# A change to a kernel

A Trainium2 kernel in raw Bass for eight cores. Each change is traced through the code before it is run; then its result is given, and at the end why.

## The inputs

From the reference program:

~~~python
kernel_name = 'mk_sandwich_d1_jaxref_1024_85deba'
def setup_inputs(seed: int = 0):
    np.random.seed(seed)
    _w = jnp.asarray
    def _L0_attn_setup():
        import jax, jax.numpy as jnp
        import numpy as np
        B, S, D = (4, 2048, 1024)
        KD, VD = (1024, 1024)
        key = jax.random.key(seed)
        ks = jax.random.split(key, 9)
        sc_in = 1.0 / np.sqrt(D)
        sc_v = 1.0 / np.sqrt(VD)
        return {'x': jax.random.normal(ks[0], (B, S, D), dtype=jnp.float32), 'Wq': jax.random.normal(ks[1], (KD, D), dtype=jnp.float32) * sc_in, 'bq': jax.random.normal(ks[2], (KD,), dtype=jnp.float32) * 0.01, 'Wk': jax.random.normal(ks[3], (KD, D), dtype=jnp.float32) * sc_in, 'bk': jax.random.normal(ks[4], (KD,), dtype=jnp.float32) * 0.01, 'Wv': jax.random.normal(ks[5], (VD, D), dtype=jnp.float32) * sc_in, 'bv': jax.random.normal(ks[6], (VD,), dtype=jnp.float32) * 0.01, 'Wo': jax.random.normal(ks[7], (D, VD), dtype=jnp.float32) * sc_v, 'bo': jax.random.normal(ks[8], (D,), dtype=jnp.float32) * 0.01}
    _L0_attn_in = _L0_attn_setup()
    def _L0_ffn_setup():
        import jax, jax.numpy as jnp
        import numpy as np
        INT4_QMAX = 7.0
        def simulate_quantize_int4(w):
            scale = jnp.max(jnp.abs(w)) / INT4_QMAX
            q = jnp.clip(jnp.round(w / scale), -8.0, 7.0)
            return q * scale
        key = jax.random.key(seed)
        k_x, k_w, k_bias, k_a, k_b = jax.random.split(key, 5)
        d_in, features, rank = (1024, 1024, 16)
        x = jax.random.normal(k_x, (4, 8192, d_in), dtype=jnp.float32)
        kernel = jax.random.normal(k_w, (d_in, features), dtype=jnp.float32)
        bias = jax.random.normal(k_bias, (features,), dtype=jnp.float32)
        a = jax.random.normal(k_a, (d_in, rank), dtype=jnp.float32) * (1.0 / np.sqrt(d_in))
        b = jax.random.normal(k_b, (rank, features), dtype=jnp.float32) * 0.01
        return {'x': x, 'kernel': kernel, 'bias': bias, 'a': a, 'b': b}
    _L0_ffn_in = _L0_ffn_setup()
    _d = {
        "L0_attn_x": _L0_attn_in["x"],
        "L0_attn_Wq": _L0_attn_in["Wq"],
        "L0_attn_bq": _L0_attn_in["bq"],
        "L0_attn_Wk": _L0_attn_in["Wk"],
        "L0_attn_bk": _L0_attn_in["bk"],
        "L0_attn_Wv": _L0_attn_in["Wv"],
        "L0_attn_bv": _L0_attn_in["bv"],
        "L0_attn_Wo": _L0_attn_in["Wo"],
        "L0_attn_bo": _L0_attn_in["bo"],
        "L0_ffn_kernel": _L0_ffn_in["kernel"],
        "L0_ffn_bias": _L0_ffn_in["bias"],
        "L0_ffn_a": _L0_ffn_in["a"],
        "L0_ffn_b": _L0_ffn_in["b"],
    }
    _x0 = _d["L0_attn_x"]
    _d["L0_attn_x"] = jax.random.normal(jax.random.fold_in(jax.random.key(seed), 1), (16, 4096, 1024), dtype=_x0.dtype)
    del _x0
    return _d
~~~

## The kernel

This version passes the check below. Parts that the changes do not touch are left out, as marked.

~~~python
import numpy as np
from contextlib import ExitStack
import concourse.bass as bass
import concourse.mybir as mybir
from concourse.bass_utils import run_bass_kernel_spmd
F32 = mybir.dt.float32
BF16 = mybir.dt.bfloat16
AF = mybir.ActivationFunctionType
ALU = mybir.AluOpType
AX = mybir.AxisListType
D = 1024
SEQ = 4096
NSEQ = 2
EPS = 1e-5
NEGBIG = -1.0e30
# ... lines 16 to 86 left out
BORD = [(0, t) for t in (19, 31, 10, 30, 0, 29, 11, 28, 1, 27, 12, 26, 2, 25, 13, 24, 3, 23, 14, 22, 4, 21, 9, 20, 5, 18, 8, 17,
# ... lines 88 to 99 left out
def pieces(i):
    n = BORD[i][1] + 1
    return [(0, n)] if n <= 12 else [(0, n // 2), (n // 2, n)]
NB = len(BORD)
NPC = [len(pieces(i)) for i in range(NB)]
CP = [sum(NPC[:i]) for i in range(NB + 1)]
NCH = [(t + 4) // 4 for _, t in BORD]
CS = [sum(NCH[:i]) for i in range(NB + 1)]
# ... lines 108 to 114 left out
        elif st[0] in ("N", "V"):
# ... lines 116 to 118 left out
PNUM = {k: n for n, k in enumerate(PUSE)}
def build_nc():
    nc = bass.Bass("TRN2", target_bir_lowering=False, dynamic_dma_scratch_size=1024)
    x_in = nc.dram_tensor("x", [NSEQ, SEQ, D], F32, kind="ExternalInput").ap()
# ... lines 123 to 132 stand in the diff
    h_scr = nc.dram_tensor("h_scr", [8, 128, 4096], BF16, kind="Internal").ap()
    v_scr = nc.dram_tensor("v_scr", [8, 128, 4096], BF16, kind="Internal").ap()
# ... lines 135 to 142 stand in the diff
            return ec(nc.sbuf_tensor(name, [parts, cols], dt))
        def over(name, cols, dt):
            with nc.sbuf_tensor(name, [128, cols], dt) as t:
                pass
            return t
        with nc.sbuf_tensor("wqb", [128, 8192], BF16) as wqb, nc.sbuf_tensor("wkb", [128, 8192], BF16) as wkb:
            pass
        with nc.sbuf_tensor("wvb", [128, 8192], BF16) as wvb, nc.sbuf_tensor("hP2", [128, 4096], BF16) as hP2:
            pass
        with nc.sbuf_tensor("under_xe", [128, 16384], BF16), nc.sbuf_tensor("xe", [128, 4096], F32) as xe:
            pass
        with nc.sbuf_tensor("fbst", [128, 1024], F32) as fbst:
            pass
        hT = sb("hT", 8 * 4096, BF16)
        wst = over("wst", 16384, F32)
        V = sb("V", 8 * 4096, BF16)
        woTb = over("woTb", 8192, BF16)
        W = sb("W", 8192, BF16)
        with nc.sbuf_tensor("M", [128, 8192], BF16) as M:
            with nc.sbuf_tensor("hP", [128, 4096], BF16) as hP, nc.sbuf_tensor("bkB", [128, 1024], BF16) as bkB, \
                    nc.sbuf_tensor("bvB", [128, 1024], BF16) as bvB, nc.sbuf_tensor("bqb", [128, 8], BF16) as bqb:
                pass
            with nc.sbuf_tensor("N", [128, 8192], BF16) as N, nc.sbuf_tensor("Gst", [128, 4096], BF16) as Gst, \
                    nc.sbuf_tensor("u", [128, 1024], F32) as u, nc.sbuf_tensor("h", [128, 3072], BF16) as h:
                pass
        SA = sb("SA", 4096, F32)
        P = sb("P", 4096, BF16)
        PT = sb("PT", 2 * 4096, BF16)
# ... lines 171 to 188 stand in the diff
        g0 = sb("g0", 9, F32)
# ... lines 190 to 196 stand in the diff
            with nc.psum_tensor(name, [128, 1024], BF16) as t:
                pass
            return t
# ... lines 200 to 203 left out
        X0 = ps("X0", 512, F32)
        O = ps("O", 1024, F32)
        with nc.psum_tensor("T2", [128, 1024], BF16) as T2, nc.psum_tensor("T3", [128, 1024], BF16) as T3:
            pass
        F = ps("F", 1024, F32)
        TP = (T0, T1, T2, T3, T0, T2, T3, T0)
        SR, PP = (S0, S1, S2), (O, F)
# ... lines 211 to 218 stand in the diff
            sem(n) for n in ("bias_d", "castq_d", "castk_d", "castv_d", "casto_d", "ones_d"))
        m_d, m_eva, m_evv, u_d, u_ev, gc_d, gc_ev, bo_d, bo_ev, n_d, n_ev = (
            sem(n) for n in ("m_d", "m_eva", "m_evv", "u_d", "u_ev", "gc_d", "gc_ev", "bo_d", "bo_ev", "n_d", "n_ev"))
        x_ld = [sem(f"x_ld{i}") for i in range(4)]
        tp_d, tp_eva, tp_evv, idb_d = sem("tp_d"), sem("tp_eva"), sem("tp_evv"), sem("idb_d")
        xe_ld = [sem(f"xe_ld{i}") for i in range(4)]
        a_bn, a_ag, a_ve, a_r, a_nb, h_d, c_d, c0_d = (
            sem(n) for n in ("a_bn", "a_ag", "a_ve", "a_r", "a_nb", "h_d", "c_d", "c0_d"))
        g_d, g_ev, v_d, v_ev = (sem(n) for n in ("g_d", "g_ev", "v_d", "v_ev"))
        dram_st = [sem(f"dram_st{i}") for i in range(4)]
        hs_st = [sem(f"hs_st{i}") for i in range(8)]
        vs_st = [sem(f"vs_st{i}") for i in range(8)]
        fm_d, fq_d, fs_d, fw_d, fz_d, fb4_d = (sem(n) for n in ("fm_d", "fq_d", "fs_d", "fw_d", "fz_d", "fb4_d"))
        gq_ld = [sem(f"gq_ld{i}") for i in range(3)]
        hl_ld = [sem(f"hl_ld{i}") for i in range(8)]
        vl_ld = [sem(f"vl_ld{i}") for i in range(8)]
        s_d, abs_d, mk_d, mx_d, mm_d, nm_d, exp_d, pv_d = (
# ... lines 236 to 242 stand in the diff
        ol_d, ov_d, xv_d, fv_d, fb_d, fg_d, fr_d, fn_d, z_d, cf_d, y_d = (
            sem(n) for n in ("ol_d", "ov_d", "xv_d", "fv_d", "fb_d", "fg_d", "fr_d", "fn_d", "z_d", "cf_d", "y_d"))
        def pair_free(e, num):
            if num == 0:
                e.wait_ge(m_eva, 7)
                e.wait_ge(m_evv, 7)
                return
            if num == 1:
                e.wait_ge(m_eva, 8)
                e.wait_ge(m_evv, 8)
# ... lines 253 to 259 stand in the diff
                e.wait_ge(n_ev, i + 1)
            else:
                e.wait_ge(v_ev, i + 1)
        def sA(n, lo, hi=None):
            b = (n % 4) * 24
            return stA[:, b + lo:b + (lo + 1 if hi is None else hi)]
        def sB(i, lo, hi=None):
            b = (i % 4) * 64
            return st[:, b + lo:b + (lo + 1 if hi is None else hi)]
        def xs(i):
            return xr[:, (i % 4) * 1024:(i % 4 + 1) * 1024]
        def xa(n):
            return xe[:, (n - 4) * 1024:(n - 3) * 1024] if 4 <= n < 8 else xs(n)
# ... lines 273 to 280 left out
        def part(i, j, hh):
            o = 1024 * (4 * i + 2 * j + hh)
            return wst[:, o:o + 1024]
# ... lines 284 to 289 left out
        def tensor_prog(t):
            def merge(k, c, hh):
                mm = t.matmul(out=MB[c % 4 + 4 * hh], lhsT=wqb[:, k * 1024 + c * 128:k * 1024 + (c + 1) * 128],
# ... lines 293 to 299 stand in the diff
                    merge(k, c, 0)
# ... lines 301 to 306 stand in the diff
                for c in range(4, 8):
                    if k == 0:
                        t.wait_ge(m_evv if c % 2 else m_eva, c // 2 - 1)
                    merge(k, c, 0)
            for c in range(4, 8):
                t.wait_ge(m_evv if c % 2 else m_eva, c // 2 + 1)
                for k in range(8):
# ... lines 314 to 320 stand in the diff
                    t.matmul(out=S0[:, c:c + 1], lhsT=wkb[:, k * 1024 + c * 128:k * 1024 + (c + 1) * 128],
                             rhs=bqb[:, k:k + 1], start=(k == 0), stop=(k == 7))
            for k in range(8):
                mm = t.matmul(out=S0[:, 8:9], lhsT=bkB[:, k * 128:(k + 1) * 128], rhs=bqb[:, k:k + 1],
# ... lines 325 to 339 stand in the diff
                if i + 1 < NB:
                    scores(t, i + 1)
# ... lines 342 to 352 left out
        def first_t(t, n):
            t.wait_ge(h_d, n + 1)
            if n == 0:
                t.wait_ge(idb_d, 1)
                t.wait_ge(m_evv, 6)
            elif n == 1:
                t.wait_ge(m_eva, 6)
            elif n < 4:
                t.wait_ge(m_eva, 8)
                t.wait_ge(m_evv, 8)
            else:
                tp_free(t, (0, 2, 3, 4)[n - 4])
            for dc in range(8):
                mm = t.transpose(out=TP[n][:, dc * 128:(dc + 1) * 128], in_=hs(n)[:, dc * 128:(dc + 1) * 128], identity=identb[:])
            mm.then_inc(tp_d, 1)
        def tensor_a(t, kind, a=0, c=0):
# ... lines 369 to 372 left out
            elif kind == "G":
# ... lines 374 to 392 left out
                for dc in range(8):
                    mm = t.matmul(out=SR[n % 3][:], lhsT=M[:, dc * 1024 + c * 128:dc * 1024 + (c + 1) * 128],
# ... lines 395 to 397 left out
            elif kind == "bo":
# ... lines 399 to 403 left out
                for hh in range(2):
                    for k in range(8):
                        mm = t.matmul(out=PP[num % 2][:, hh * 512:(hh + 1) * 512], lhsT=bvB[:, k * 128:(k + 1) * 128],
# ... lines 407 to 409 left out
            elif kind == "N":
# ... lines 411 to 413 left out
                for k in range(8):
                    for hh in range(2):
                        mm = t.matmul(out=PP[num % 2][:, hh * 512:(hh + 1) * 512],
# ... lines 417 to 420 left out
            elif kind == "V":
# ... lines 422 to 425 left out
                for dc in range(8):
                    if n == 0:
                        t.wait_ge(n_ev, dc + 1)
                    for hh in range(2):
                        mm = t.matmul(out=PP[num % 2][:, hh * 512:(hh + 1) * 512],
# ... lines 431 to 451 left out
        def scores(t, i):
            seq, tile = BORD[i]
            t.wait_ge(gq_ld[i % 3], 16 * (i // 3 + 1))
            for c in range(NCH[i]):
# ... lines 456 to 464 left out
                for dc in range(8):
                    mm = t.matmul(out=SR[(j + 2) % 3][:, 0:wd], lhsT=gq(i)[:, dc * 128:(dc + 1) * 128],
                                  rhs=hT[:, sl * 4096 + dc * 512:sl * 4096 + dc * 512 + wd],
                                  start=(dc == 0), stop=(dc == 7))
                mm.then_inc(s_d, 1)
        def values(t, i):
            seq, tile = BORD[i]
            if i == NB - 1:
                t.wait_ge(z_d, NB - 4)
# ... lines 474 to 477 left out
            for h0, h1 in ((0, 1), (1, 2)) if i == NB - 1 else ((0, 2),):
                for blk in range(tile + 1):
                    for p, (lo, hi) in enumerate(pieces(i)):
# ... lines 481 to 485 left out
                    for hh in range(h0, h1):
                        mm = t.matmul(out=values_pair(i)[:, hh * 512:(hh + 1) * 512],
# ... lines 488 to 490 left out
                mm.then_inc(pv_d, 1)
        def ffn(t, i):
# ... lines 493 to 504 stand in the diff
            elif i == NB - 3:
                t.wait_ge(x1_d, NB - 1)
            elif i == NB - 2:
                t.wait_ge(x1_d, NB)
            elif i == NB - 1:
                t.wait_ge(z_d, NB - 3)
            elif i:
                t.wait_ge(z_d, i)
# ... lines 513 to 516 left out
            for h0, h1 in ((0, 1), (1, 2)) if i == NB - 1 else ((0, 2),):
                for dc in range(8):
                    for hh in range(h0, h1):
                        t.matmul(out=ffn_bank(i, hh), lhsT=h2T[:, o + dc * 128:o + (dc + 1) * 128],
                                 rhs=W[:, dc * 1024 + hh * 512:dc * 1024 + (hh + 1) * 512], start=(dc == 0), stop=False)
                t.wait_ge(xa_ev, i + 1)
                for hh in range(h0, h1):
                    mm = t.matmul(out=ffn_bank(i, hh), lhsT=xaT[:, (i % 2) * 128:(i % 2 + 1) * 128],
                                  rhs=B4[:, hh * 512:(hh + 1) * 512], start=False, stop=True)
                mm.then_inc(ff_d, 1)
        def vector_prog(v):
# ... lines 528 to 544 stand in the diff
            m_evac_v(v, 3, 1)
            cast_q(v, 2, 1)
            cast_q(v, 3, 1)
            v.tensor_copy(out=identb[:], in_=identf[:]).then_inc(idb_d, 1)
# ... lines 549 to 553 left out
            stats(v, 2)
            stats(v, 3)
            m_evac_v(v, 7, 1)
# ... lines 557 to 574 stand in the diff
                    if first and here:
                        xa_evac(v, i - 2)
                    attn_out(v, i - 1)
                    if early and not first and here:
                        xa_evac(v, i - 2)
                    attn_out2(v, i - 1)
                if i + 1 < NB:
                    row_max(v, i + 1, i - 2 if here and not early else None)
# ... lines 583 to 593 left out
            xa_evac(v, NB - 1)
            ffn_sum(v, NB - 3)
            ffn_stats(v, NB - 2)
# ... lines 597 to 602 stand in the diff
            else:
                v.wait_ge(w_ld[2 * i], 16)
            for k in (2 * i, 2 * i + 1):
                v.tensor_copy(out=wqb[:, k * 1024 + 512 * hh:k * 1024 + 512 * hh + 512],
                              in_=part(i, 0, hh)[:, (k % 2) * 512:(k % 2) * 512 + 512]).then_inc(castq_d, 1)
# ... lines 608 to 612 left out
        def first_t_evac(e, n):
            e.wait_ge(tp_d, n + 1)
            g = AORD[n // 4][1]
            dst = hT[:, g * 4096:(g + 1) * 4096].rearrange("p (dc j) -> p dc j", dc=8)[:, :, (n % 4) * 128:(n % 4 + 1) * 128]
            src = TP[n].ap().rearrange("p (dc j) -> p dc j", dc=8)
            if n % 2:
                e.tensor_copy(out=dst, in_=src).then_inc(tp_evv, 1)
            else:
                e.activation(out=dst, in_=src, func=AF.Identity, scale=1.0).then_inc(tp_eva, 1)
        def stats(v, n):
            xt = xa(n)
# ... lines 624 to 629 left out
            v.bn_stats(out=sA(n, 0, 6), in_=xt[:, 0:512])
            v.bn_stats(out=sA(n, 6, 12), in_=xt[:, 512:1024]).then_inc(a_bn, 1)
            v.wait_ge(a_bn, n + 1)
            v.bn_aggr(out=sA(n, 12, 14), in_=sA(n, 0, 12)).then_inc(a_ag, 1)
        def vector_a(v, kind, a=0, c=0):
            if kind == "L":
                stats(v, a)
            elif kind == "PT" and a % 2:
                first_t_evac(v, a)
# ... lines 639 to 641 left out
                merge_cast(v, a, c)
            elif kind == "J":
                n = a
# ... lines 645 to 656 stand in the diff
                v.wait_ge(gc_ev, 1)
                v.tensor_add(out=cq[:, seq * 32 + tt:seq * 32 + tt + 1], in0=sA(n, 16), in1=g0[:, 8:9]).then_inc(c0_d, 1)
            elif kind == "bo":
                v.wait_ge(bo_d, 1)
                v.wait_ge(bo_ld, 16)
# ... lines 662 to 676 left out
            elif kind == "fkmax":
                v.wait_ge(w_ld[a], 48)
                v.tensor_reduce(out=fq[:, a:a + 1], in_=wst[:, a * 1024:(a + 1) * 1024], axis=AX.X, op=ALU.max,
                                apply_absolute_value=True).then_inc(fm_d, 1)
                if a == 0:
                    v.wait_ge(fm_d, 8)
                    v.tensor_reduce(out=fq[:, 8:9], in_=fq[:, 0:8], axis=AX.X, op=ALU.max).then_inc(fs_d, 1)
            elif kind == "Q" and a == 0:
                v.wait_ge(fq_d, 1)
                v.tensor_reduce(out=fq[0:1, 9:10], in_=X0[0:1, 0:128], axis=AX.X, op=ALU.max).then_inc(fs_d, 1)
# ... lines 687 to 691 left out
                v.tensor_scalar(out=fq[0:1, 13:14], in0=fq[0:1, 12:13], scalar1=fq[0:1, 12:13], scalar2=EPS,
                                op0=ALU.mult, op1=ALU.mult).then_inc(fs_d, 1)
            elif kind == "Q":
                v.wait_ge(fq_d, 2)
                v.tensor_copy(out=fq[:, 16:18], in_=X0[:, 128:130]).then_inc(fs_d, 1)
                v.wait_ge(fs_d, 6)
            elif kind == "ZB":
                v.wait_ge(fb_ld, 80)
                v.tensor_scalar_mul(out=B4[:], in0=fbst[:], scalar1=fq[:, 16:17]).then_inc(fb4_d, 1)
            elif kind == "Z":
                v.tensor_scalar(out=wst[:, a * 1024:(a + 1) * 1024], in0=wst[:, a * 1024:(a + 1) * 1024],
                                scalar1=fq[:, 16:17], scalar2=MAGIC, op0=ALU.mult, op1=ALU.add).then_inc(fz_d, 1)
                v.wait_ge(fz_d, 9 - a)
                v.tensor_scalar(out=W[:, a * 1024:(a + 1) * 1024], in0=wst[:, a * 1024:(a + 1) * 1024],
                                scalar1=MAGIC, scalar2=7.0, op0=ALU.subtract, op1=ALU.min).then_inc(fw_d, 1)
        def row_max(v, i, xa):
# ... lines 708 to 719 stand in the diff
            if NCH[i] > 1:
                v.reduce_max(out=sB(i, 53), in_=sB(i, 54, 54 + NCH[i]), axis=AX.X).then_inc(mm_d, 1)
                src = sB(i, 53)
            else:
                v.tensor_copy(out=sB(i, 53), in_=sB(i, 54)).then_inc(mm_d, 1)
                src = sB(i, 53)
            v.wait_ge(mm_d, i + 1)
            v.tensor_scalar_mul(out=sB(i, 62), in0=src, scalar1=-1.0).then_inc(nm_d, 1)
# ... lines 728 to 736 stand in the diff
            if i == NB - 1:
                v.wait_ge(pv_d, NB + 1)
            v.bn_stats(out=sB(i, 6, 12), in_=values_pair(i)[:, 512:1024]).then_inc(ob_d, 1)
            v.wait_ge(ob_d, i + 1)
            v.bn_aggr(out=sB(i, 12, 14), in_=sB(i, 0, 12)).then_inc(oa_d, 1)
        def attn_out(v, i):
            v.wait_ge(x_ld[i % 4], 16 * ((NA + i) // 4))
            v.wait_ge(or_d, i + 1)
            v.scalar_tensor_tensor(out=xs(i), in0=values_pair(i)[:], scalar=sB(i, 15), in1=xs(i), op0=ALU.mult,
                                   op1=ALU.add).then_inc(x1_d, 1)
        def attn_out2(v, i):
            v.wait_ge(x1_d, i + 1)
            v.bn_stats(out=sB(i, 20, 26), in_=xs(i)[:, 0:512])
            v.bn_stats(out=sB(i, 26, 32), in_=xs(i)[:, 512:1024]).then_inc(xb_d, 1)
            v.wait_ge(xb_d, i + 1)
            v.bn_aggr(out=sB(i, 32, 34), in_=sB(i, 20, 32)).then_inc(xg_d, 1)
        def ffn_stats(v, i):
            v.wait_ge(ff_d, i + 1)
            v.bn_stats(out=sB(i, 36, 42), in_=ffn_bank(i, 0))
            if i == NB - 1:
                v.wait_ge(ff_d, NB + 1)
            v.bn_stats(out=sB(i, 42, 48), in_=ffn_bank(i, 1)).then_inc(fb_d, 1)
            v.wait_ge(fb_d, i + 1)
            v.bn_aggr(out=sB(i, 48, 50), in_=sB(i, 36, 48)).then_inc(fg_d, 1)
        def ffn_sum(v, i):
            v.wait_ge(fr_d, i + 1)
            if i not in (NB - 4, NB - 1):
                v.scalar_tensor_tensor(out=xs(i), in0=(O if i == NB - 3 else F)[:], scalar=sB(i, 50), in1=xs(i), op0=ALU.mult,
                                       op1=ALU.add).then_inc(z_d, 1)
                return
# ... lines 767 to 786 stand in the diff
            for i in range(1, 4):
                cast_k(s, i, 1)
# ... lines 789 to 792 left out
            m_evac_s(s, 4, 1)
            ln1(s, 0)
# ... lines 795 to 802 stand in the diff
            s.wait_ge(v_d, NA)
            softmax(s, 0)
            for i in range(NB + 1):
                if i + 1 < NB:
                    for c in range(min(5, NCH[i + 1])):
                        scores_abs(s, i + 1, c)
                        if c == min(2, NCH[i + 1]) - 1 and i >= 3:
# ... lines 810 to 812 left out
                if 0 <= i - 1 < NB:
# ... lines 814 to 816 left out
                    s.activation(out=h2[:, ((i - 1) % 2) * 1024:((i - 1) % 2 + 1) * 1024], in_=xs(i - 1), func=AF.Identity,
                                 bias=sB(i - 1, 35), scale=sB(i - 1, 34)).then_inc(h2_d, 1)
                if 0 <= i + 1 < NB:
                    for c in range(5, NCH[i + 1]):
                        scores_abs(s, i + 1, c)
                    softmax(s, i + 1)
# ... lines 823 to 833 stand in the diff
            s.activation(out=xs(i), in_=xs(i), func=AF.Identity, bias=sB(i, 52), scale=1.0).then_inc(y_d, 1)
            seq, tile = BORD[i]
            s.wait_ge(y_d, i + 1)
            s.dma_start(out=y_out[seq, tile * 128:(tile + 1) * 128, :], in_=xs(i)).then_inc(dram_st[i % 4], 16)
        def reload(s, sl, values):
# ... lines 839 to 842 left out
            else:
                s.wait_ge(hs_st[7 - sl], 16)
# ... lines 845 to 851 stand in the diff
                s.activation(out=wkb[:, k * 1024 + 512 * hh:k * 1024 + 512 * hh + 512],
                             in_=part(i, 1, hh)[:, (k % 2) * 512:(k % 2) * 512 + 512], func=AF.Identity,
                             scale=1.0).then_inc(castk_d, 1)
        def m_evac_s(s, c, hh):
            s.wait_ge(m_d, m_done(c, hh))
            s.activation(out=m_part(c, hh), in_=MB[c % 4 + 4 * hh], func=AF.Identity, scale=1.0 / 32.0).then_inc(m_eva, 1)
        def ln1(s, n):
            s.wait_ge(a_nb, n + 1)
            if n == 4:
                s.wait_ge(gc_d, 1)
            if n >= 11:
                s.wait_ge(hx_tr[(n - 3) % 4], 16 * ((n - 3) // 4 - 1))
                s.wait_ge(c_d, JDONE[n - 3])
            s.activation(out=hs(n), in_=xa(n),
                         func=AF.Identity, bias=sA(n, 15), scale=sA(n, 14)).then_inc(h_d, 1)
        def scalar_a(s, kind, a=0, c=0):
            if kind == "H":
                ln1(s, a)
            elif kind == "PT" and a % 2 == 0:
                first_t_evac(s, a)
            elif kind == "S":
                for c in range(NCH[a]):
# ... lines 874 to 876 left out
            elif kind == "C" and c == 1 and a < 4:
                s.wait_ge(w_ld[2 * a + 1], 32 if 2 * a + 1 < 8 else 16)
                s.activation(out=woTb[:, a * 1024:(a + 1) * 1024], in_=wst[:, (2 * a + 1) * 1024:(2 * a + 2) * 1024],
                             func=AF.Identity, scale=1.0).then_inc(casto_d, 1)
            elif kind == "G":
# ... lines 882 to 886 left out
                dst = Gst[:, pr * 1024:(pr + 1) * 1024].rearrange("p (tl dc j) -> p tl dc j", tl=4, dc=2)[:, :, c % 2, :]
                s.activation(out=dst, in_=SR[n % 3].ap().rearrange("p (tl j) -> p tl j", tl=4), func=AF.Identity,
                             bias=g0[:, c:c + 1], scale=1.0).then_inc(g_ev, 1)
# ... lines 890 to 898 left out
            elif kind == "N":
# ... lines 900 to 903 left out
                s.activation(out=N[:, a * 1024:(a + 1) * 1024], in_=PP[PNUM["N", a] % 2][:], func=AF.Identity,
                             scale=1.0).then_inc(n_ev, 1)
        def scores_abs(s, i, c):
            seq, tile = BORD[i]
# ... lines 908 to 915 left out
            s.activation(out=SA[:, c * 512:c * 512 + wd], in_=SR[(j + 2) % 3][:, 0:wd], func=AF.Abs,
                         bias=cq[:, seq * 32 + tile:seq * 32 + tile + 1], scale=1.0).then_inc(abs_d, 1)
        def softmax(s, i):
            s.wait_ge(nm_d, i + 1)
            for p, (lo, hi) in enumerate(pieces(i)):
# ... lines 921 to 923 left out
                s.activation(out=P[:, lo * 128:hi * 128], in_=SA[:, lo * 128:hi * 128], func=AF.Exp, bias=sB(i, 62),
                             scale=1.0, accum_out=sB(i, (63, 17)[p])).then_inc(exp_d, 1)
        def sync_prog(sp):
            for i in range(4):
# ... lines 928 to 934 stand in the diff
                xa_load(sp, n)
            for step in ASTEPS:
# ... lines 937 to 949 left out
            for i in range(-1, NB + 2):
                if 0 <= i - 1 < NB:
                    j = i - 1
                    sp.wait_ge(h2_d, j + 1)
                    if j >= 2:
                        sp.wait_ge(ff_d, j - 1)
                    sp.dma_start(out=h2T[:, (j % 2) * 1024:(j % 2 + 1) * 1024].rearrange("p (c j) -> p c j", c=8),
                                 in_=h2[:, (j % 2) * 1024:(j % 2 + 1) * 1024], transpose=True).then_inc(h2_tr[j % 2], 16)
                if 0 <= i + 1 < NB:
# ... lines 959 to 966 left out
                    for p, (lo, hi) in enumerate(pieces(j)):
# ... lines 968 to 971 left out
                if 0 <= i - 3 and i + 1 < NB:
                    sp.wait_ge(dram_st[(i - 3) % 4], 16 * (len(AORD) + (i - 3) // 4 + 1))
                    x_load(sp, i + 1)
            seq, tile = BORD[NB - 1]
            for hh in range(2):
                sp.wait_ge(y_d, NB + hh)
                sp.dma_start(out=y_out[seq, tile * 128:(tile + 1) * 128, hh * 512:(hh + 1) * 512],
                             in_=xs(NB - 1)[:, hh * 512:(hh + 1) * 512]).then_inc(dram_st[3], 16)
            for k in range(4):
                sp.wait_ge(dram_st[k], 16 * (len(AORD) + NB // 4 + (k == 3)))
        def xa_load(sp, n):
# ... lines 983 to 987 left out
            sp.dma_start(out=xa(n), in_=x_in[seq, tt * 128:(tt + 1) * 128, :]).then_inc(ld, 16)
# ... lines 989 to 992 left out
        def merge_load(sp, k, j):
            if j == 0:
                sp.wait_ge(castq_d, 16)
            sp.wait_ge(castk_d, 16)
# ... lines 997 to 1005 stand in the diff
            seq, tile = BORD[i]
            sp.dma_start(out=xs(i), in_=x_in[seq, tile * 128:(tile + 1) * 128, :]).then_inc(x_ld[i % 4], 16)
        def stored(i):
            seq, tile = BORD[i]
            return AORD.index((seq, tile // 4)) + 1
        def g_load(sp, i):
            seq, tile = BORD[i]
            sp.dma_start(out=gq(i), in_=g_scr[seq, tile]).then_inc(gq_ld[i % 3], 16)
        def sync_a(sp, kind, a=0, c=0):
            if kind == "T":
# ... lines 1016 to 1030 left out
                dst = hT[:, g * 4096:(g + 1) * 4096].rearrange("p (dc j) -> p dc j", dc=8)[:, :, (n % 4) * 128:(n % 4 + 1) * 128]
                if n >= 12:
                    sp.wait_ge(hx_tr[n % 4], 16 * (n // 4 - 2))
                sp.dma_start(out=dst, in_=hs(n), transpose=True).then_inc(hx_tr[n % 4], 16)
# ... lines 1035 to 1041 left out
            elif kind == "BO":
                sp.dma_start(out=boT[:], in_=bo_h).then_inc(bo_ld, 16)
# ... lines 1044 to 1090 left out
        def attn_scale(g, i):
            g.wait_ge(exp_d, CP[i + 1])
            rowsum = sB(i, 63)
            if NPC[i] == 2:
                rowsum = sB(i, 18)
                g.tensor_add(out=rowsum, in0=sB(i, 63), in1=sB(i, 17)).then_inc(ol_d, 1)
                g.wait_ge(ol_d, CP[i + 1] - i - 1)
            g.tensor_scalar(out=sB(i, 14), in0=rowsum, scalar1=rowsum, scalar2=EPS, op0=ALU.mult,
                            op1=ALU.mult).then_inc(oe_d, 1)
            g.wait_ge(oe_d, i + 1)
            g.wait_ge(oa_d, i + 1)
            g.tensor_add(out=sB(i, 36), in0=sB(i, 13), in1=sB(i, 14)).then_inc(ov_d, 1)
            g.wait_ge(ov_d, i + 1)
            g.tensor_tensor(out=sB(i, 15), in0=sB(i, 36), in1=mhalf[:], op=ALU.pow).then_inc(or_d, 1)
            g.wait_ge(or_d, i + 1)
            g.tensor_scalar(out=sB(i, 16), in0=sB(i, 12), scalar1=sB(i, 15), scalar2=-1.0, op0=ALU.mult,
                            op1=ALU.mult).then_inc(om_d, 1)
            g.wait_ge(xg_d, i + 1)
            g.tensor_scalar_add(out=sB(i, 19), in0=sB(i, 33), scalar1=EPS).then_inc(xv_d, 1)
            g.wait_ge(xv_d, i + 1)
            g.tensor_tensor(out=sB(i, 34), in0=sB(i, 19), in1=mhalf[:], op=ALU.pow).then_inc(r2_d, 1)
            g.wait_ge(r2_d, i + 1)
            g.tensor_scalar(out=sB(i, 35), in0=sB(i, 32), scalar1=sB(i, 34), scalar2=-1.0, op0=ALU.mult,
                            op1=ALU.mult).then_inc(n2_d, 1)
        def ffn_scale(g, i):
            g.wait_ge(fg_d, i + 1)
            g.tensor_add(out=sB(i, 53), in0=sB(i, 49), in1=fq[:, 17:18]).then_inc(fv_d, 1)
            g.wait_ge(fv_d, i + 1)
            g.tensor_tensor(out=sB(i, 50), in0=sB(i, 53), in1=mhalf[:], op=ALU.pow).then_inc(fr_d, 1)
            g.wait_ge(fr_d, i + 1)
            g.tensor_scalar(out=sB(i, 51), in0=sB(i, 48), scalar1=sB(i, 50), scalar2=-1.0, op0=ALU.mult,
                            op1=ALU.mult).then_inc(fn_d, 1)
            g.wait_ge(fn_d, i + 1)
            g.tensor_add(out=sB(i, 52), in0=sB(i, 51), in1=sB(i, 16)).then_inc(cf_d, 1)
# ... lines 1125 to 1129 left out
    return nc
_CACHE = {}
def lay_out(inputs):
# ... lines 1133 to 1148 stand in the diff
    x = np.ascontiguousarray(np.asarray(inputs["L0_attn_x"], dtype=np.float32))
    base = lay_out(inputs)
    if "nc" not in _CACHE:
# ... lines 1152 to 1154 left out
    for c in range(8):
        m = dict(base)
        m["x"] = np.ascontiguousarray(x[2 * c:2 * c + 2])
        in_maps.append(m)
    res = run_bass_kernel_spmd(nc, in_maps, core_ids=list(range(8)))
    y = np.concatenate([r["y"] for r in res.results], axis=0)
    return y.reshape(16, SEQ, D)
# ... lines 1162 to 1164 left out
~~~

## The check

Each version is built for the chip and then run in the instruction-level simulator with its race detector on. The run must end, and the outputs must be finite and agree with the reference within bounds. A version can fail by a data race, a semaphore race, a deadlock, NaN or inf, wrong values, a read of memory that it has not written, or a refusal by the build. The simulator fills memory that was never written with NaN and refuses most reads of bytes that still belong to an earlier tile.

## Change 1, to the kernel above

~~~diff
--- before.py
+++ after.py
@@ -123,10 +123,9 @@
     w_h = {n: nc.dram_tensor(n, [D, D], F32, kind="ExternalInput").ap()
            for n in ("wv", "woT", "fk")}
     w_h.update({n: nc.dram_tensor(n, [2, 4, 128, 1024], F32, kind="ExternalInput").ap() for n in ("wq", "wk")})
-    bc_h = {n: nc.dram_tensor(n, [128, 8], F32, kind="ExternalInput").ap() for n in ("bq", "bk", "bv")}
     bo_h = nc.dram_tensor("bo", [128, D], F32, kind="ExternalInput").ap()
     fbias_h = nc.dram_tensor("fbias", [1, D], F32, kind="ExternalInput").ap()
-    fa_h = nc.dram_tensor("fa", [128, 128], F32, kind="ExternalInput").ap()
+    fab_h = nc.dram_tensor("fab", [128, 152], F32, kind="ExternalInput").ap()
     fb_h = nc.dram_tensor("fb", [16, D], F32, kind="ExternalInput").ap()
     y_out = nc.dram_tensor("y", [NSEQ, SEQ, D], F32, kind="ExternalOutput").ap()
     g_scr = nc.dram_tensor("g_scr", [NSEQ, 32, 128, 1024], BF16, kind="Internal").ap()
@@ -135,8 +134,8 @@
     ident_f_h = nc.inline_tensor(np.eye(128, dtype=np.float32), "ident_f").ap()
     qq = np.arange(128)[:, None]
     kk = np.arange(128)[None, :]
-    mask_h = nc.inline_tensor(np.where(kk <= qq, 0.0, NEGBIG).astype(np.float32), "mask_h").ap()
-    one16_h = nc.inline_tensor((np.arange(128)[:, None] == 16).astype(np.float32), "one16_h").ap()
+    mo_h = nc.inline_tensor(np.concatenate([np.where(kk <= qq, 0.0, NEGBIG), (qq // 32 == kk // 32) | (qq == 16), qq == 16],
+                                           axis=1).astype(np.float32), "mo_h").ap()
     with ExitStack() as ctx:
         ec = ctx.enter_context
         def sb(name, cols, dt, parts=128):
@@ -171,18 +170,20 @@
         h2 = sb("h2", 2 * 1024, BF16)
         h2T = sb("h2T", 2 * 1024, BF16)
         ec(nc.sbuf_tensor("gap", [128, 1024], BF16))
-        a_f = over("a_f", 128, F32)
         with nc.sbuf_tensor("junk", [128, 1024], BF16) as junk, nc.sbuf_tensor("boT", [128, 1024], F32) as boT:
             pass
         Gq = sb("Gq", 3 * 1024, BF16)
         xr = sb("xr", 4 * 1024, F32)
-        mask = sb("mask", 128, F32)
+        mo = sb("mo_s", 257, F32)
+        mask, bmask, one16 = mo[:, 0:128], mo[:, 128:256], mo[:, 256:257]
+        xq = sb("xq", 2 * 32, F32)
         a_bf = sb("a_bf", 256, BF16)
-        identf = over("identf", 128, F32)
+        with nc.sbuf_tensor("identf", [128, 128], F32) as identf, nc.sbuf_tensor("fab_s", [128, 152], F32) as fab:
+            pass
+        a_f, bcol = fab[:, 0:128], fab[:, 128:152]
         B4 = sb("B4", 1024, BF16)
         identb = over("identb", 128, BF16)
         xaT = sb("xaT", 256, BF16)
-        one16 = sb("one16", 1, F32)
         cq = sb("cq", 64, F32)
         st = sb("st", 4 * 64, F32)
         stA = sb("stA", 4 * 24, F32)
@@ -190,7 +191,6 @@
         fq = sb("fq", 32, F32)
         mhalf = sb("mhalf", 1, F32)
         onesf = sb("onesf", 128, F32, 1)
-        bcol = sb("bcol", 24, F32)
         def ps(name, cols, dt):
             return ec(nc.psum_tensor(name, [128, cols], dt))
         def bank_of_two_kinds(name):
@@ -211,8 +211,7 @@
         MB = (S0[:], S1[:], S2[:], X0[:], O[:, 0:512], O[:, 512:1024], F[:, 0:512], F[:, 512:1024])
         def sem(name):
             return ec(nc.semaphore(name))
-        cst_ld, fb_ld, bo_ld = sem("cst_ld"), sem("fb_ld"), sem("bo_ld")
-        kh_ld = [sem(f"kh_ld{i}") for i in range(4)]
+        cst_ld, bc_ld, fb_ld, bo_ld = (sem(n) for n in ("cst_ld", "bc_ld", "fb_ld", "bo_ld"))
         qh_ld = [sem(f"qh_ld{i}") for i in range(4)]
         w_ld = [sem(f"w_ld{i}") for i in range(16)]
         bias_d, castq_d, castk_d, castv_d, casto_d, ones_d = (
@@ -236,7 +235,7 @@
             sem(n) for n in ("s_d", "abs_d", "mk_d", "mx_d", "mm_d", "nm_d", "exp_d", "pv_d"))
         ob_d, oa_d, oe_d, or_d, om_d, x1_d, xb_d, xg_d, r2_d, n2_d = (
             sem(n) for n in ("ob_d", "oa_d", "oe_d", "or_d", "om_d", "x1_d", "xb_d", "xg_d", "r2_d", "n2_d"))
-        h2_d, xp_d, xa_ev, ff_d = (sem(n) for n in ("h2_d", "xp_d", "xa_ev", "ff_d"))
+        h2_d, xp_d, xq_d, xa_ev, ff_d = (sem(n) for n in ("h2_d", "xp_d", "xq_d", "xa_ev", "ff_d"))
         hx_tr = [sem(f"hx_tr{i}") for i in range(4)]
         h2_tr = [sem(f"h2_tr{i}") for i in range(2)]
         pt_tr = [[sem(f"pt_tr{i}{p}") for p in range(2)] for i in range(2)]
@@ -253,7 +252,7 @@
                 return
             kind, i = PUSE[num - 2]
             if kind == "u":
-                e.wait_ge(u_ev, 1)
+                e.wait_ge(u_ev, 2)
             elif kind == "bo":
                 e.wait_ge(bo_ev, 1)
             elif kind == "N":
@@ -293,7 +292,17 @@
                               rhs=wkb[:, k * 1024 + hh * 512:k * 1024 + (hh + 1) * 512], start=(k == 0), stop=(k == 7))
                 if k == 7:
                     mm.then_inc(m_d, 1)
+            def u_part(k, hh):
+                mm = t.matmul(out=O[:, 512:1024] if hh else F[:, 512:1024], lhsT=bkB[:, k * 128:(k + 1) * 128],
+                              rhs=wqb[:, k * 1024 + hh * 512:k * 1024 + (hh + 1) * 512], start=(k == 0), stop=(k == 7))
+                if k == 7:
+                    mm.then_inc(u_d, 1)
             for k in range(8):
+                if k in (4, 6):
+                    t.wait_ge(bias_d, 2)
+                    t.wait_ge(castq_d, 2 * k - 4)
+                    for kk in range(2 * k - 8, 2 * k - 4):
+                        u_part(kk, 0)
                 t.wait_ge(castq_d, k + 1)
                 t.wait_ge(castk_d, k + 1)
                 for c in range(4):
@@ -301,6 +310,8 @@
             for k in range(8):
                 t.wait_ge(castk_d, 9 + k)
                 for c in range(4):
+                    if k == 0 and c == 3:
+                        t.wait_ge(u_ev, 1)
                     merge(k, c, 1)
             for k in range(8):
                 t.wait_ge(castq_d, 9 + k)
@@ -314,7 +325,7 @@
                     merge(k, c, 1)
             first_t(t, 0)
             first_t(t, 1)
-            t.wait_ge(bias_d, 4)
+            t.wait_ge(bias_d, 5)
             t.wait_ge(m_eva, 5)
             for c in range(8):
                 for k in range(8):
@@ -325,15 +336,10 @@
                               start=(k == 0), stop=(k == 7))
             mm.then_inc(gc_d, 1)
             first_t(t, 2)
+            first_t(t, 3)
             pair_free(t, 0)
-            for hh in range(2):
-                if hh:
-                    first_t(t, 3)
-                for k in range(8):
-                    mm = t.matmul(out=O[:, hh * 512:(hh + 1) * 512], lhsT=bkB[:, k * 128:(k + 1) * 128],
-                                  rhs=wqb[:, k * 1024 + hh * 512:k * 1024 + (hh + 1) * 512],
-                                  start=(k == 0), stop=(k == 7))
-            mm.then_inc(u_d, 1)
+            for k in range(8):
+                u_part(k, 1)
             for step in ASTEPS:
                 tensor_a(t, *step)
             for i in range(NB):
@@ -493,12 +499,10 @@
             o = (i % 2) * 1024
             t.wait_ge(h2_tr[i % 2], 16 * (i // 2 + 1))
             if i:
-                t.wait_ge(xa_ev, i)
+                t.wait_ge(xq_d, i)
             for dc in range(8):
-                q = 32 * (dc % 4)
-                mm = t.matmul(out=X0[q:q + 32, 0:128], lhsT=a_bf[:, dc * 32:(dc + 1) * 32],
-                              rhs=h2T[:, o + dc * 128:o + (dc + 1) * 128], start=(dc < 4), stop=(dc >= 4),
-                              tile_position=(0, q))
+                mm = t.matmul(out=X0[:, 0:32], lhsT=h2T[:, o + dc * 128:o + (dc + 1) * 128],
+                              rhs=a_bf[:, dc * 32:(dc + 1) * 32], start=(dc == 0), stop=(dc == 7))
             mm.then_inc(xp_d, 1)
             if i == NB - 4:
                 t.wait_ge(abs_d, CS[NB])
@@ -528,17 +532,18 @@
             v.memset(a_bf[:], 0.0).then_inc(bias_d, 1)
             for i in range(4):
                 cast_q(v, i, 0)
+                if i == 1:
+                    v.wait_ge(bc_ld, 16)
+                    spread(v, bkB, 8).then_inc(bias_d, 1)
+            u_evac(v, 0)
             m_evac_v(v, 1, 0)
             m_evac_v(v, 3, 0)
-            v.wait_ge(cst_ld, 16 * 7)
+            v.wait_ge(cst_ld, 16 * 3)
             v.wait_ge(bias_d, 1)
             v.tensor_copy(out=a_bf.ap().rearrange("p (dc r) -> p dc r", r=32)[:, :, 0:16],
-                          in_=a_f.ap().rearrange("p (dc r) -> p dc r", r=16)).then_inc(bias_d, 1)
+                          in_=a_f.rearrange("p (dc r) -> p dc r", r=16)).then_inc(bias_d, 1)
             v.tensor_copy(out=bqb[:], in_=bcol[:, 0:8]).then_inc(bias_d, 1)
-            for dst, c0 in ((bkB, 8), (bvB, 16)):
-                r = v.tensor_copy(out=dst.ap().rearrange("p (k j) -> p k j", k=8),
-                                  in_=bcol[:, c0:c0 + 8].unsqueeze(2).to_broadcast([128, 8, 128]))
-            r.then_inc(bias_d, 1)
+            spread(v, bvB, 16).then_inc(bias_d, 1)
             cast_q(v, 0, 1)
             cast_q(v, 1, 1)
             m_evac_v(v, 1, 1)
@@ -557,18 +562,17 @@
             first_t_evac(v, 1)
             v.wait_ge(gc_d, 1)
             v.tensor_scalar_mul(out=g0[:], in0=S0[:, 0:9], scalar1=1.0 / 32.0).then_inc(gc_ev, 1)
+            first_t_evac(v, 3)
             stats(v, 4)
             stats(v, 5)
-            first_t_evac(v, 3)
+            u_evac(v, 1)
             stats(v, 6)
             stats(v, 7)
-            v.wait_ge(u_d, 1)
-            v.tensor_scalar_mul(out=u[:], in0=O[:], scalar1=1.0 / 32.0).then_inc(u_ev, 1)
             for step in ASTEPS:
                 vector_a(v, *step)
             for i in range(NB):
-                first = i + 1 >= NB or BORD[i + 1][1] < 2
-                early = first or NCH[i + 1] <= 3
+                first = i + 1 >= NB or BORD[i + 1][1] < 5
+                early = first or NCH[i + 1] <= (4 if BORD[i - 1][1] < 4 else 3)
                 here = i >= 2 and i < NB - 2
                 if 0 <= i - 1:
                     attn_stats(v, i - 1)
@@ -597,6 +601,13 @@
             ffn_stats(v, NB - 1)
             ffn_sum(v, NB - 2)
             ffn_sum(v, NB - 1)
+        def spread(v, dst, c0):
+            return v.tensor_copy(out=dst.ap().rearrange("p (k j) -> p k j", k=8),
+                                 in_=bcol[:, c0:c0 + 8].unsqueeze(2).to_broadcast([128, 8, 128]))
+        def u_evac(v, hh):
+            v.wait_ge(u_d, hh + 1)
+            v.tensor_scalar_mul(out=u[:, hh * 512:(hh + 1) * 512], in0=O[:, 512:1024] if hh else F[:, 512:1024],
+                                scalar1=1.0 / 32.0).then_inc(u_ev, 1)
         def cast_q(v, i, hh):
             if hh:
                 v.wait_ge(qh_ld[i], 16)
@@ -645,12 +656,12 @@
                 seq, g = AORD[n // 4]
                 tt = 4 * g + n % 4
                 v.wait_ge(h_d, n + 1)
-                v.wait_ge(u_ev, 1)
+                v.wait_ge(u_ev, 2)
                 if JDONE[n] > 1:
                     v.wait_ge(c_d, JDONE[n] - 1)
                     v.wait_ge(c0_d, JDONE[n] - 1)
                 else:
-                    v.wait_ge(bias_d, 4)
+                    v.wait_ge(bias_d, 5)
                 v.scalar_tensor_tensor(out=junk[:], in0=hs(n), scalar=1.0, in1=u[:],
                                        op0=ALU.mult, op1=ALU.mult, accum_out=sA(n, 16)).then_inc(c_d, 1)
                 v.wait_ge(c_d, JDONE[n])
@@ -708,12 +719,12 @@
             seq, tile = BORD[i]
             for c in range(NCH[i]):
                 wd = min(512, 128 * (tile + 1) - 512 * c)
-                if c == NCH[i] - 1 and xa is not None:
+                if c == NCH[i] - (1 if NCH[i] > 5 else 2) and xa is not None:
                     xa_evac(v, xa)
                 v.wait_ge(abs_d, CS[i] + c + 1)
                 if c == NCH[i] - 1:
                     dg = SA[:, tile * 128:(tile + 1) * 128]
-                    v.tensor_add(out=dg, in0=dg, in1=mask[:]).then_inc(mk_d, 1)
+                    v.tensor_add(out=dg, in0=dg, in1=mask).then_inc(mk_d, 1)
                     v.wait_ge(mk_d, i + 1)
                 v.reduce_max(out=sB(i, 54 + c), in_=SA[:, c * 512:c * 512 + wd], axis=AX.X).then_inc(mx_d, 1)
             v.wait_ge(mx_d, CS[i + 1])
@@ -728,9 +739,16 @@
         def xa_evac(v, i):
             v.wait_ge(xp_d, i + 1)
             if i >= 2:
+                v.wait_ge(xa_ev, i - 1)
+            xt = xq[:, (i % 2) * 32:(i % 2 + 1) * 32]
+            v.transpose(out=xt, in_=X0[:, 0:32]).then_inc(xq_d, 1)
+            v.wait_ge(xq_d, i + 1)
+            if i >= 2:
                 v.wait_ge(ff_d, i - 1)
-            v.tensor_scalar_add(out=xaT[:, (i % 2) * 128:(i % 2 + 1) * 128], in0=X0[:, 0:128],
-                                scalar1=one16[:]).then_inc(xa_ev, 1)
+            v.scalar_tensor_tensor(out=xaT[:, (i % 2) * 128:(i % 2 + 1) * 128].rearrange("p (b j) -> p b j", b=4),
+                                   in0=xt.unsqueeze(1).to_broadcast([128, 4, 32]), scalar=one16,
+                                   in1=bmask.rearrange("p (b j) -> p b j", b=4), op0=ALU.add,
+                                   op1=ALU.mult).then_inc(xa_ev, 1)
         def attn_stats(v, i):
             v.wait_ge(pv_d, i + 1)
             v.bn_stats(out=sB(i, 0, 6), in_=values_pair(i)[:, 0:512])
@@ -767,20 +785,25 @@
             for hh in range(2):
                 xh = xs(i)[:, hh * 512:(hh + 1) * 512]
                 r = v.scalar_tensor_tensor(out=xh, in0=ffn_bank(i, hh), scalar=sB(i, 50), in1=xh, op0=ALU.mult, op1=ALU.add)
-                if hh or i == NB - 1:
+                if i == NB - 1:
+                    r.then_inc(z_d, 1)
+                    v.wait_ge(z_d, NB + hh)
+                    v.wait_ge(cf_d, NB)
+                    v.tensor_scalar_add(out=xh, in0=xh, scalar1=sB(i, 52)).then_inc(y_d, 1)
+                elif hh:
                     r.then_inc(z_d, 1)
         def ffn_out(v, i):
             ffn_stats(v, i)
             ffn_sum(v, i)
         def scalar_prog(s):
-            for dst, src in ((mask, mask_h), (a_f, fa_h), (one16, one16_h), (identf, ident_f_h)):
-                s.dma_start(out=dst[:], in_=src).then_inc(cst_ld, 16)
-            for i, n in enumerate(("bq", "bk", "bv")):
-                s.dma_start(out=bcol[:, 8 * i:8 * i + 8], in_=bc_h[n]).then_inc(cst_ld, 16)
+            s.dma_start(out=bcol, in_=fab_h[:, 128:152]).then_inc(bc_ld, 16)
             s.wait_ge(ones_d, 1)
             s.activation(out=fq[:, 31:32], in_=mhalf[:], func=AF.Identity, scale=1.0)
             for i in range(4):
                 cast_k(s, i, 0)
+                if i == 1:
+                    for dst, src in ((a_f, fab_h[:, 0:128]), (identf[:], ident_f_h), (mo[:], mo_h)):
+                        s.dma_start(out=dst, in_=src).then_inc(cst_ld, 16)
             cast_k(s, 0, 1)
             m_evac_s(s, 0, 0)
             m_evac_s(s, 2, 0)
@@ -795,8 +818,8 @@
             ln1(s, 1)
             m_evac_s(s, 6, 1)
             ln1(s, 2)
+            ln1(s, 3)
             first_t_evac(s, 0)
-            ln1(s, 3)
             first_t_evac(s, 2)
             for step in ASTEPS:
                 scalar_a(s, *step)
@@ -823,11 +846,6 @@
             finish_y(s, NB - 4)
             finish_y(s, NB - 3)
             finish_y(s, NB - 2)
-            s.wait_ge(cf_d, NB)
-            for hh in range(2):
-                xh = xs(NB - 1)[:, hh * 512:(hh + 1) * 512]
-                s.wait_ge(z_d, NB + hh)
-                s.activation(out=xh, in_=xh, func=AF.Identity, bias=sB(NB - 1, 52), scale=1.0).then_inc(y_d, 1)
         def finish_y(s, i):
             s.wait_ge(z_d, i + 1)
             s.wait_ge(cf_d, i + 1)
@@ -845,7 +863,7 @@
                 s.dma_start(out=hT[:, sl * 4096:(sl + 1) * 4096], in_=h_scr[7 - sl]).then_inc(hl_ld[sl], 16)
         def cast_k(s, i, hh):
             if hh:
-                s.wait_ge(kh_ld[i], 16)
+                s.wait_ge(w_ld[8 + i], 16)
             else:
                 s.wait_ge(w_ld[2 * i + 1], 16)
             for k in (2 * i, 2 * i + 1):
@@ -928,7 +946,7 @@
                 for j, wn in enumerate(("wq", "wk")):
                     sp.dma_start(out=part(i, j, 0), in_=w_h[wn][0, i]).then_inc(w_ld[2 * i + j], 16)
             for i in range(4):
-                sp.dma_start(out=part(i, 1, 1), in_=w_h["wk"][1, i]).then_inc(kh_ld[i], 16)
+                sp.dma_start(out=part(i, 1, 1), in_=w_h["wk"][1, i]).then_inc(w_ld[8 + i], 16)
             for i in range(4):
                 sp.dma_start(out=part(i, 0, 1), in_=w_h["wq"][1, i]).then_inc(qh_ld[i], 16)
             for n in range(8):
@@ -997,9 +1015,9 @@
             sp.dma_start(out=wst[:, (2 * k + j) * 1024:(2 * k + j + 1) * 1024],
                          in_=w_h["woT" if j else "wv"][k * 128:(k + 1) * 128, :]).then_inc(w_ld[2 * k + j], 16)
         def merge_cast(e, k, j):
-            e.wait_ge(w_ld[2 * k + j], 32 if 2 * k + j < 8 else 16)
+            e.wait_ge(w_ld[2 * k + j], 32 if 2 * k + j < 12 else 16)
             if j == 0:
-                e.wait_ge(u_d, 1)
+                e.wait_ge(u_d, 2)
             e.tensor_copy(out=(woTb if j else wvb)[:, k * 1024:(k + 1) * 1024],
                           in_=wst[:, (2 * k + j) * 1024:(2 * k + j + 1) * 1024]).then_inc(casto_d if j else castv_d, 1)
         def x_load(sp, i):
@@ -1133,16 +1151,16 @@
     def f32(name):
         return np.ascontiguousarray(np.asarray(inputs[name], dtype=np.float32))
     def cols(name):
-        return np.ascontiguousarray(f32(name).reshape(8, 128).T)
+        return f32(name).reshape(8, 128).T
     def halves(name):
         return np.ascontiguousarray(f32(name).reshape(4, 2, 128, 2, 512).transpose(3, 0, 2, 1, 4).reshape(2, 4, 128, 1024))
     return {
         "wq": halves("L0_attn_Wq"), "wk": halves("L0_attn_Wk"), "wv": f32("L0_attn_Wv"),
         "woT": np.ascontiguousarray(f32("L0_attn_Wo").T), "fk": f32("L0_ffn_kernel"),
-        "bq": cols("L0_attn_bq"), "bk": cols("L0_attn_bk"), "bv": cols("L0_attn_bv"),
         "bo": np.ascontiguousarray(np.broadcast_to(f32("L0_attn_bo"), (128, D))),
         "fbias": f32("L0_ffn_bias").reshape(1, D),
-        "fa": np.ascontiguousarray(f32("L0_ffn_a").reshape(8, 128, 16).transpose(1, 0, 2).reshape(128, 128)),
+        "fab": np.concatenate([f32("L0_ffn_a").reshape(8, 128, 16).transpose(1, 0, 2).reshape(128, 128),
+                               cols("L0_attn_bq"), cols("L0_attn_bk"), cols("L0_attn_bv")], axis=1),
         "fb": f32("L0_ffn_b"),
     }
 def kernel(**inputs):
~~~

### Trace

1. Hunks in the diff's order:
- Inputs: bq, bk, bv and fa become `fab_h` [128,152]; the mask, block mask and one16 become `mo_h` [128,257].
- SBUF: `mo`, `xq`, and `fab` placed after `identf` under B4; `a_f` and `bcol` become views.
- Semaphores: `bc_ld` and `xq_d` are added and `kh_ld` is dropped; `u_ev` reaches 2.
- Tensor: `u_part` half 0 goes to F high during the merges, half 1 to O high later; `first_t(3)` moves earlier.
- `ffn`: X0[:, 0:32], with tokens on partitions.
- Vector: `spread`, `u_evac`, new `first`/`early` limits, mask view, two-stage `xa_evac`, last-tile output adds.
- Scalar: constant loads move; `ln1(3)` precedes `first_t_evac(0)`; the last output block is removed.
- `w_ld[8+i]` replaces `kh_ld`; `merge_cast` thresholds change; host layout changes.

2. Space, in bytes per partition. hT, V and W take 147456; SA, P and PT 40960; h2, h2T and the gap 10240; Gq 6144; xr 16384. That is 221184.
The small tensors are 1028+256+512+2048+512+256+1024+384+36+128+4+512 = 6700, giving 227884.
224 KiB less a 1024-byte scratch, read as bytes per partition, is 228352. About 0.4 KiB remains, so it fits on that reading.
`identf` and `fab` take 1120 of B4's 2048 bytes. The readers of `fab` and B4's writer "ZB" are all Vector instructions, with Vector's own waits between them; `identf` is also read by Tensor's "Q" transpose, which Vector waits for through `fq_d` before "ZB".

3. Is `mo_h` right? The concatenation has widths 128, 128 and 1, and booleans promote to float. `fab` is 128+24 = 152 columns, matching `fab_h`. Both fit their tiles.

4. Early `u_part`. At k=4, `t.wait_ge(castq_d, 4)` covers rows 0..3; at k=6, the wait for 8 covers rows 4..7.
`bias_d` counts memset 1, bkB 2, a_bf 3, bqb 4, bvB 5, so the waits for 2 and 5 match.
The destination F[:, 512:1024] is MB[7]. Concurrent merges with hh=0 use MB[0..3], so no zero region is shared.
Merge c=3, hh=1 reuses MB[7] after `t.wait_ge(u_ev, 1)`, which `u_evac(v, 0)` supplies. Vector reaches that with only `castq` loads and `u_d` 1 before it, so there is no cycle.
`u` lies at 184–188 KiB, beyond hP, bkB, bvB and bqb, so the early write hits nothing live.

5. Late half. `first_t(t, 3)` writes T3, which is F high, after m_eva and m_evv reach 8. `h_d` 4 comes from `ln1(s, 3)`, now ahead of the transpose evacuations.
`u_part(k, 1)` then writes O high after `pair_free(t, 0)`.
Vector's `first_t_evac(v, 3)` needs tp_d 4, which Tensor reaches before `u_part`; `u_evac(v, 1)` follows. The chain is acyclic.
`merge_cast` waits u_d 2 before overwriting wqb through wvb, and "J" waits u_ev 2.

6. `w_ld[8+i]`. Its first 16 is the second half of wk. `merge_load` adds the next only after `sp.wait_ge(castk_d, 16)`, past every cast that waited for the first.
`merge_cast` wants 32 for indices below 12. "fkmax" and Scalar's "C" use indices below 8 only. The two uses are ordered.

7. The low-rank path. The matmul gives [128 tokens, 32]; columns 16..31 are zero through the a_bf memset.
A 32×32 transpose puts token 32b+j, rank r at partition 32b+r, column j. Multiplying by `bmask` keeps only block b, while partition 16 is 0+1 in every column.
That suits a B4 with a copy of fb in each quadrant. The loads are not printed, but the previous layout also used partitions in four quadrants with one16 at 16.
Operands: one PSUM input to the transpose, then SBUF inputs all starting at partition 0. The Trainium skill's VectorE page gives DVE 32×32 block transposes into SBUF; it does not say whether a PSUM source is allowed.

8. Ordering there. Transpose i waits xa_ev i-1, so xq's reader i-2 is done. The second operation waits xq_d i+1 and ff_d i-1. Tensor rewrites X0 after xq_d i. Each reuse is covered.

9. Placement of `xa_evac`: can it be skipped or block? Exactly one branch fires. The `row_max` branch needs NCH at least 4, so index NCH-2 exists.
For NCH of 6 or more it stays at the last chunk, after `attn_out2(i-1)`, which Scalar needs before chunks 5 on. For 5 or fewer, Scalar takes every absolute value before h2(i-1), so scores do not wait for it.
`first` now covers tiles 2 to 4, but already fired at i=3 for tile 0. Tensor's order between `ffn` and `values` is left out; no cycle shows.

10. The last output. `finish_y` on Scalar still does `...bias=sB(i, 52), scale=1.0).then_inc(y_d, 1)` and then `s.wait_ge(y_d, i + 1)` before its DMA. The removed block was also on Scalar, so these increments came from one queue.
Now Vector does `v.tensor_scalar_add(out=xh, in0=xh, scalar1=sB(i, 52)).then_inc(y_d, 1)` twice. Its data are ready: z_d reaches NB then NB+1, and cf_d reaches NB.

11. Can Vector's increments arrive before Scalar's? Before its add, Vector waits for fr_d NB, z_d NB+hh and cf_d NB, supplied by GpSimd and Vector itself. None requires `finish_y(NB-2)`, or even NB-3, to have run.
`finish_y(NB-2)` starts after z_d NB-1, raised by `ffn_sum(v, NB - 2)`, the step just before `ffn_sum(v, NB - 1)`. The two engines run side by side there.
With Scalar's count at NB-2, `s.wait_ge(y_d, NB-1)` can be met by Vector's half-0 add instead of the 1024-column activation. Scalar's DMA could then send xs(NB-2) unfinished. The Trainium skill's architecture page says engines run in parallel and synchronize only through semaphores.
Sync's wait for NB has the same mixed supply: NB-2 from Scalar plus two from Vector. Its last wait, NB+1, needs all of them.

12. Weighing: loads, banks, overlays and the low-rank algebra hold on the printed lines. The y_d fault holds irrespective of timing as an unordered pair of increments against intermediate waits, and nothing earlier was found to fail. The stale DMA it permits depends on timing and is the same fault's consequence. The forecast is a semaphore race on y_d at the tail; the remaining doubts are the PSUM-source transpose and the narrow space.

Verdict before the run: it fails with a semaphore race (chance of passing: 10 in 100).

### Result

The version failed with a semaphore race.

~~~text
SemaphoreRace: DVE (I-13541) increments semaphore 253:y_d from 63 to 64 and is not ordered after Activation (I-15783)'s wait for it >= 61, which can be met by Activation (I-15782) (incremented it to 61) and also by this update: on hardware the wait may pass after either.
~~~

## Trying a fix

Step 11 found this fault. With NB = 64, the update from 63 to 64 is Vector's half-0 add, and the wait for 61 is Scalar's in `finish_y(NB - 4)`, earlier than the one the step chose. Vector's two adds need their own count.

~~~diff
--- before.py
+++ after.py
@@ -242,4 +242,5 @@
         ol_d, ov_d, xv_d, fv_d, fb_d, fg_d, fr_d, fn_d, z_d, cf_d, y_d = (
             sem(n) for n in ("ol_d", "ov_d", "xv_d", "fv_d", "fb_d", "fg_d", "fr_d", "fn_d", "z_d", "cf_d", "y_d"))
+        yl_d = sem("yl_d")
         def pair_free(e, num):
             if num == 0:
@@ -790,5 +791,5 @@
                     v.wait_ge(z_d, NB + hh)
                     v.wait_ge(cf_d, NB)
-                    v.tensor_scalar_add(out=xh, in0=xh, scalar1=sB(i, 52)).then_inc(y_d, 1)
+                    v.tensor_scalar_add(out=xh, in0=xh, scalar1=sB(i, 52)).then_inc(yl_d, 1)
                 elif hh:
                     r.then_inc(z_d, 1)
@@ -993,5 +994,5 @@
             seq, tile = BORD[NB - 1]
             for hh in range(2):
-                sp.wait_ge(y_d, NB + hh)
+                sp.wait_ge(yl_d, hh + 1)
                 sp.dma_start(out=y_out[seq, tile * 128:(tile + 1) * 128, hh * 512:(hh + 1) * 512],
                              in_=xs(NB - 1)[:, hh * 512:(hh + 1) * 512]).then_inc(dram_st[3], 16)
~~~

Scalar alone then raises `y_d`, to 63, and Vector alone raises `yl_d`, to 1 and 2, which Sync awaits before each half's store. The final `dram_st` waits still cover Scalar's stores. One more semaphore should fit, since change 1 dropped four and added two. The values of the new low-rank path were possibly not yet compared, which is the main remaining risk. Chance of passing: 90 in 100.

The patched version passed the check.

The run confirms that the separate count removes the race and that the outputs agree with the reference; the patched version was not run on a chip. The patch cures the fault, since `y_d` now has Scalar as its sole source and `yl_d` has Vector. It adds no wait and gives up no part of the change, at the price of one semaphore, which the build accepted. The remaining risk that the forecast named, in the values, did not appear.

## Why change 1 failed

A wait for at least a count must not be satisfiable by an increment that is ordered neither after the wait nor after the increments it counted. The race message names such an increment, Vector's from 63 to 64, against Scalar's wait for 61. Before the change, Scalar raised every count of `y_d` in one queue, the last two after `finish_y(s, NB - 2)`, which protected its waits. On a chip a stray count could release the DMA of `xs(i)` before its activation finishes, storing incomplete rows.

The trace in hindsight. The forecast was right. Steps 10 and 11 decided it.

Step 4 is false in "with only `castq` loads and `u_d` 1 before it": `v.wait_ge(bc_ld, 16)` also precedes `u_evac(v, 0)`. Scalar's first DMA raises it, so no cycle follows.

Step 11's Sync case, two Vector increments on top of NB-2, was harmless to Sync's data, since NB needs at least one Vector add and NB+1 needs both; it is gone with `yl_d`. Step 7 rested on unprinted `fb` loads, step 9 on left-out Tensor order. The patched version keeps the space layout, the PSUM-source transpose and the low-rank path unchanged, which settles those doubts for build and simulator, not for the chip.

To carry over. When a change moves the last increments of a counting semaphore to another engine, check every intermediate wait on it, and ask whether the new engine's increment is ordered after that wait or after the increments that it counts; if neither, order it so or give it its own semaphore.
